# A change to a kernel

A Trainium2 kernel in raw Bass. Each change is traced through the code before it is run; then its result is given, and at the end why.

## The inputs

From the reference program:

~~~python
kernel_name = 'mk_conv_attn_hybrid_d2_conv_nchw512_r4_a742fb'
~~~

The reference program's inputs, by name, type and shape:

~~~text
x: float32 [4, 128, 16, 16]
L0_conv_gn_g: float32 [128]
L0_conv_gn_b: float32 [128]
L0_conv_pin_w: float32 [128, 128]
L0_conv_pin_b: float32 [128]
L0_conv_ln1_g: float32 [128]
L0_conv_ln1_b: float32 [128]
L0_conv_vproj_w: float32 [128, 128]
L0_conv_vproj_b: float32 [128]
L0_conv_mvp_w: float32 [128, 128]
L0_conv_mvp_b: float32 [128]
L0_conv_soff_w: float32 [128, 128]
L0_conv_soff_b: float32 [128]
L0_conv_attw_w: float32 [128, 64]
L0_conv_attw_b: float32 [64]
L0_conv_mop_w: float32 [128, 128]
L0_conv_mop_b: float32 [128]
L0_conv_dout_w: float32 [128, 128]
L0_conv_dout_b: float32 [128]
L0_conv_ln3_g: float32 [128]
L0_conv_ln3_b: float32 [128]
L0_conv_geglu_w: float32 [128, 1024]
L0_conv_geglu_b: float32 [1024]
L0_conv_dense_w: float32 [512, 128]
L0_conv_dense_b: float32 [128]
L0_conv_pout_w: float32 [128, 128]
L0_conv_pout_b: float32 [128]
L1_attn_wq: float32 [128, 128]
L1_attn_wk: float32 [128, 128]
L1_attn_wv: float32 [128, 128]
L1_attn_wproj: float32 [128, 128]
L1_ffn_gate_weight: float32 [16, 128]
L1_ffn_w1: float32 [16, 512, 128]
L1_ffn_w2: float32 [16, 128, 512]
~~~

## The kernel

This version passes the check below. Parts that the changes do not touch are left out, as marked.

~~~python
from contextlib import ExitStack
import concourse.bass as bass
from concourse import mybir
ALU = mybir.AluOpType
ACT = mybir.ActivationFunctionType
AX_X = mybir.AxisListType.X
F32 = mybir.dt.float32
BF16 = mybir.dt.bfloat16
F32R = mybir.dt.float32r
U32 = mybir.dt.uint32
I32 = mybir.dt.int32
P = 128
B, C, HW = 4, 128, 256
T = B * HW
TILES = T // P
HALF = T // 2
NH, DH, NP = 8, 16, 8
HP = NH * NP
GROUPS = 8
# ... lines 20 to 26 stand in the diff
EPS = 1e-5
ROUND = 1.5 * 2 ** 23
def columns(**widths):
    at, where = 0, {}
    for name, n in widths.items():
        where[name] = (at, at + n)
# ... lines 33 to 43 stand in the diff
        def sem(name):
            return ctx.enter_context(nc.semaphore(name))
        ps = ctx.enter_context(nc.psum_tensor("ps", [P, 8, 512], F32))
        ones_mean = sb("ones_mean", [P, P])
        ident = sb("ident", [P, P])
# ... lines 49 to 55 left out
        own_i = sb("own_i", [P, E, E], I32)
        own_f = sb("own_f", [P, E, E])
        eps_c = sb("eps_c", [P, 1])
# ... lines 59 to 70 stand in the diff
        arena = sb("arena", [P, E * FT * P])
        w2_sb = arena[:, :].rearrange("f (n d) -> f n d", d=P)
        def W(name):
            a, b = WAT[name]
            return w_sb[:, a:b]
# ... lines 76 to 81 left out
        def tok(name):
            return sb(name, [P, TILES, C])
        x_sb = sb("x_sb", [P, T])
# ... lines 85 to 87 left out
        q_c = sb("q_c", [P, T])
# ... lines 89 to 92 left out
        gelu_g = sb("gelu_g", [P, 2, HALF])
        ff = sb("ff", [P, GE, T])
        x1_k = tok("x1_k")
        z1 = q_c
# ... lines 97 to 120 left out
        proj = sb("proj", [P, TILES, 3 * HP])
# ... lines 122 to 132 left out
        wk3 = sb("wk3", [P, TILES, HP, NK])
        terms_t = sb("terms_t", [P, 2, T], BF16)
        val = sb("val", [P, B, NH, NK, DH])
        n_val = B * NH * NK * DH
        hot_words = 2 * NP * HALF // 2
        hot = arena[:, 0:hot_words].bitcast(BF16).rearrange("r (u p b q) -> r u p b q", u=2, p=NP, b=B)
        val_p = [arena[:, hot_words + i * n_val // 2:hot_words + (i + 1) * n_val // 2].bitcast(BF16).rearrange(
            "r (b h k d) -> r b h k d", b=B, h=NH, k=NK) for i in range(PARTS)]
        at_r = hot_words + PARTS * n_val // 2
        val_r = arena[:, at_r:at_r + n_val].rearrange("r (b h k d) -> r b h k d", b=B, h=NH, k=NK)
# ... lines 143 to 158 stand in the diff
        top = sb("top", [P, TILES, 8])
        top_i = sb("top_i", [P, TILES, 8], U32)
        top_f = sb("top_f", [P, TILES, TOPK])
# ... lines 162 to 167 left out
        gap = sb("gap", [P, TILES])
# ... lines 169 to 172 left out
        route = sb("route", [P, TILES, E])
        route_t = val[0:E, :, :, :, :].rearrange("e b h k d -> e (b h k d)")[:, 0:T]
        cnt = sb("cnt", [P, E])
# ... lines 176 to 183 stand in the diff
        h_col = sb("h_col", [P, 2, FT, E])
        y_mean = sb("y_mean", [E, P])
# ... lines 186 to 192 stand in the diff
        gn_moments, gn_grouped, gn_varied, gn_stded, xn_ready = sems(
            "gn_moments gn_grouped gn_varied gn_stded xn_ready")
        pin_mm, t0_ready, fuse_mm, fuse_ready = sems("pin_mm t0_ready fuse_mm fuse_ready")
        lns = {n: {k: sem(f"{n}_{k}") for k in ("var", "std", "rstd", "norm", "turned", "out")}
               for n in ("ln1", "ln3", "lna", "lnf")}
        proj_mm, proj_ready, val_mm, val_ready, val_p0, val_r1, val_p1 = sems(
            "proj_mm proj_ready val_mm val_ready val_p0 val_r1 val_p1")
        logit_sub, logit_exp, x_abs, hat_x_ready, rest_ready, y_abs, hat_y_ready = sems(
            "logit_sub logit_exp x_abs hat_x_ready rest_ready y_abs hat_y_ready")
        terms_ready, terms_mm, terms_t_ready, wk3_ready = sems("terms_ready terms_mm terms_t_ready wk3_ready")
        dist_mm, hot_ready, g_ready, g_free, prod_free = sems("dist_mm hot_ready g_ready g_free prod_free")
        msda_mm, msda_c_ready, out_mm, t1_ready, t1_mm, t1_c_ready = sems(
# ... lines 205 to 214 stand in the diff
            "lg_mm gap_ready e2_ready route_ready rt_mm route_t_ready cnt_mm")
        z2_parted, w1h_ready, w1_parted, mb_mm, xm_ready, h_mm, h_used = sems(
            "z2_parted w1h_ready w1_parted mb_mm xm_ready h_mm h_used")
        hmean_ready, hcol_ready, y_mm, y_ready, moe_mm, y_out_ready = sems(
            "hmean_ready hcol_ready y_mm y_ready moe_mm y_out_ready")
        def half(t, h):
            return t[:, h * HALF:(h + 1) * HALF]
        def four(t, h):
            return t[:, 4 * h:4 * h + 4, :].rearrange("k t c -> k (t c)")
        def rows4(t):
# ... lines 225 to 231 stand in the diff
            a = WAT["attw"][1]
            for b in range(B):
                sp.dma_start(x_sb[:, b * HW:(b + 1) * HW], x[b]).then_inc(ld_x[b], 16)
            sp.dma_start(v_sb[:, :], vectors).then_inc(ld_v, 16)
# ... lines 236 to 244 stand in the diff
            sp.dma_start(w2_sb, w2_t).then_inc(ld_w2, 16)
            with sp.Fori(0, E // 2 - 1) as i:
                for n in range(2):
                    sp.wait_ge(w1_parted, 2 * i + n + 1)
                    sp.dma_start(w1_sb[:, n, :], w1_t[bass.ds(2 * i + 2 + n, 1)].rearrange("e d f -> (e d) f")).then_inc(
                        ld_w1[n], 16)
            for h in range(2):
                sp.wait_ge(y_out_ready, h + 1)
                sp.dma_start(out[2 * h:2 * h + 2].rearrange("b c l -> c b l"),
                             half(y_out, h).rearrange("c (b l) -> c b l", b=2)).then_inc(stored, 16)
# ... lines 255 to 271 stand in the diff
                                    base=0, pattern=[[-1, P]], channel_multiplier=1).then_inc(consts, 1)
            nc.gpsimd.iota(row_i[:, :], pattern=[[0, 1]], base=0, channel_multiplier=1).then_inc(consts, 1)
            nc.gpsimd.iota(expert_i[:, :], pattern=[[1, E]], base=0, channel_multiplier=0).then_inc(consts, 1)
# ... lines 275 to 277 left out
            s3 = sel[:, :, :, :].rearrange("k h p j -> k (h p) j")
            nc.gpsimd.iota(s3, pattern=[[0, 4 * NP], [-2, P]], base=0, channel_multiplier=0,
                           allow_small_or_imprecise_dtypes=True).then_inc(sel_ready, 1)
            for k, (op, fill) in enumerate([(ALU.is_equal, 0.0), (ALU.not_equal, 1.0), (ALU.not_equal, 1.0)]):
# ... lines 282 to 301 stand in the diff
                nc.gpsimd.tensor_copy(half(z2_h, h).bitcast(F32R), half(z2, h)).then_inc(z2_parted, 1)
            for h in range(2):
                pool.wait_ge(z2_parted, h + 1)
                nc.gpsimd.tensor_tensor(half(z2_l, h), half(z2, h), half(z2_h, h), ALU.subtract).then_inc(z2_parted, 1)
            with pool.Fori(0, E // 2) as i:
                for n in range(2):
                    pool.wait_ge(ld_w1[n], 16 * i + 16)
                    pool.wait_ge(h_mm, 2 * FT * i + FT * n + FT)
                    nc.gpsimd.tensor_tensor(w1_h[:, n, :], w1_sb[:, n, :],
                                            one_c[:, 0:1].to_broadcast([P, F]), ALU.mult).then_inc(w1h_ready, 1)
# ... lines 312 to 316 left out
        def _(act):
            def ln_std_of(s):
                for h in range(2):
                    act.wait_ge(s["var"], h + 1)
                    nc.scalar.activation(ln_std[:, 4 * h:4 * h + 4], ln_mv[:, 4 * h:4 * h + 4, 1], ACT.Sqrt,
                                         bias=eps_c[:, 0:1]).then_inc(s["std"], 1)
            def ln_out(s, bank, dst, gain=1.0, bias=0.0):
                for h in range(2):
                    act.wait_ge(s["turned"], 4 * (h + 1))
                    nc.scalar.activation(half(dst, h), ps[:, bank + h, :], ACT.Identity,
                                         scale=gain, bias=bias).then_inc(s["out"], 1)
# ... lines 328 to 343 left out
            for k in range(NK):
                nc.scalar.activation(hat_y[:, k, :, :], y_rest[:, :, :], ACT.Abs,
                                     bias=shift_c[:, k:k + 1]).then_inc(y_abs, 1)
            for k in range(NK):
                act.wait_ge(y_abs, k + 1)
                nc.scalar.activation(hat_y[:, k, :, :], hat_y[:, k, :, :], ACT.Relu,
                                     scale=-1.0, bias=1.0).then_inc(hat_y_ready, 1)
# ... lines 351 to 354 left out
            def one_hots(i, u):
                act.wait_ge(g_ready, 4 * i + 2 * u + 1)
                for c in range(NP // 2):
                    act.wait_ge(dist_mm, 8 * i + 4 * u + c + 1)
                    nc.scalar.activation(hot[:, u, 2 * c:2 * c + 2, :, :],
                                         ps[:, 2 * (c % 2):2 * (c % 2) + 2, :].rearrange("r p (b q) -> r p b q", b=B),
                                         ACT.Relu, scale=-1.0, bias=one_less_sq[:, 0:1]).then_inc(hot_ready, 1)
# ... lines 362 to 364 left out
            for h in range(2):
                act.wait_ge(msda_mm, 4 * (h + 1))
                nc.scalar.activation(half(msda_c, h), ps[:, h, :], ACT.Copy).then_inc(msda_c_ready, 1)
            ln_std_of(lns["ln3"])
            ln_out(lns["ln3"], 4, hn, V("ln3_g"), V("ln3_b"))
            n = 0
            for j in range(GE):
                for h in range(2):
# ... lines 373 to 375 left out
                    nc.scalar.activation(gelu_g[:, n % 2, :], ps[:, n % 2, :], ACT.Gelu,
                                         bias=V("geglu_b", GE + j)).then_inc(gelu_ready, 1)
                    n += 1
            for h in range(2):
                act.wait_ge(t1_mm, 4 * (h + 1))
# ... lines 381 to 398 stand in the diff
            ln_std_of(lns["lnf"])
            ln_out(lns["lnf"], 2, z2)
            for h in range(2):
                act.wait_ge(x2_mm, 4 * (h + 1))
                nc.scalar.activation(half(x2_c, h), ps[:, 6 + h, :], ACT.Copy).then_inc(x2_c_ready, 1)
            act.wait_ge(gap_ready, 1)
            nc.scalar.activation(e2[:, :], gap[:, :], ACT.Exp).then_inc(e2_ready, 1)
            with act.Fori(0, E // 2) as i:
                for n in range(2):
                    for f in range(FT):
                        act.wait_ge(h_mm, 2 * FT * i + FT * n + f + 1 + H_CREDIT)
# ... lines 410 to 413 left out
                        act.wait_ge(h_used, 2 * FT * i + FT * n + f + 1 + FREE_CREDIT)
        @block.vector
        def _(dve):
            count = [0]
            def link(ins):
                count[0] += 1
                ins.then_inc(dve_step, 1)
                dve.wait_ge(dve_step, count[0])
            def ln_stats(s, src, h):
                for t in range(4 * h, 4 * h + 4):
                    ins = nc.vector.bn_stats(ln_st[:, t, :], src[:, t, :])
                link(ins)
                for t in range(4 * h, 4 * h + 4):
                    ins = nc.vector.bn_aggr(ln_mv[:, t, :], ln_st[:, t, :])
# ... lines 428 to 442 left out
            for b in range(B):
                dve.wait_ge(ld_x[b], 16)
                ins = nc.vector.bn_stats(gn_st[:, b, :], x_sb[:, b * HW:(b + 1) * HW])
            link(ins)
            for b in range(B):
                ins = nc.vector.bn_aggr(gn_mv[:, b, :], gn_st[:, b, :])
# ... lines 449 to 461 left out
            for b in range(B):
                cols = slice(b * HW, (b + 1) * HW)
                nc.vector.tensor_scalar(xn[:, cols], x_sb[:, cols], gn_scale[:, b:b + 1], gn_shift[:, b:b + 1],
                                        ALU.mult, ALU.add).then_inc(xn_ready, 1)
            for n, name in enumerate(("vproj_b", "mop_b", "dense_b")):
                nc.vector.tensor_scalar(bias_c[:, n, :], ones_mean[:, :], float(P), V(name),
                                        ALU.mult, ALU.mult).then_inc(dve_consts, 1)
            dve.wait_ge(ld_r, 16)
            for h in range(2):
                dve.wait_ge(pin_mm, 4 * (h + 1))
                nc.vector.tensor_tensor(t0_k[:, 4 * h:4 * h + 4, :], psum4(h), rows4(R("pin_b")), ALU.add).then_inc(t0_ready, 1)
                dve.wait_ge(t0_ready, h + 1)
                ln_stats(lns["ln1"], t0_k, h)
            dve.wait_ge(consts, CONSTS)
            nc.vector.tensor_copy(ident_b[:, :], ident[:, :])
            nc.vector.tensor_copy(expert_f[:, :], expert_i[:, :])
            nc.vector.tensor_scalar(own_f[:, :, :], own_i[:, :, :], 0.0, None, ALU.is_equal)
            link(nc.vector.tensor_copy(row_f[:, :], row_i[:, :]))
# ... lines 480 to 485 stand in the diff
            nc.vector.tensor_tensor(b_val[:, :], ps[:, 4, 256:384], R("mvp_b"), ALU.add).then_inc(fuse_ready, 1)
            nc.vector.tensor_tensor(b_out[:, :], ps[:, 4, 384:512], R("dout_b"), ALU.add).then_inc(fuse_ready, 1)
            nc.vector.tensor_copy(w_dp[:, :, :], psum4(5)).then_inc(fuse_ready, 1)
            nc.vector.tensor_tensor(b_dp[:, :], ps[:, 6, 0:128], R("pout_b"), ALU.add).then_inc(fuse_ready, 1)
            for t in range(TILES):
                dve.wait_ge(proj_mm, 2 * (t // 2) + 2)
                nc.vector.tensor_tensor(proj[:, t, :], ps[:, 4 + t // 2, 256 * (t % 2):256 * (t % 2) + 3 * HP],
                                        r_sb[:, RAT["soff_b"][0]:RAT["attw_b"][1]], ALU.add).then_inc(proj_ready, 1)
            dve.wait_ge(proj_ready, TILES)
            link(nc.vector.tensor_scalar(y_half[:, :, :], proj[:, :, HP:2 * HP], 0.5, (HW - 3) / 4, ALU.mult, ALU.add))
            link(nc.vector.tensor_scalar(y_half[:, :, :], y_half[:, :, :], 0.0, float(HW // 2 - 1), ALU.max, ALU.min))
            link(nc.vector.tensor_scalar(pair[:, :, :], y_half[:, :, :], ROUND, -ROUND, ALU.add, ALU.add))
# ... lines 498 to 558 left out
            for h in range(2):
                nc.vector.tensor_tensor(t0_k[:, 4 * h:4 * h + 4, :], t0_k[:, 4 * h:4 * h + 4, :], rows4(b_out[:, :]),
                                        ALU.add).then_inc(t0_ready, 1)
            for h in range(2):
                dve.wait_ge(out_mm, 4 * (h + 1))
                dve.wait_ge(t0_ready, 3 + h)
                nc.vector.tensor_tensor(t1_k[:, 4 * h:4 * h + 4, :], psum4(2 + h), t0_k[:, 4 * h:4 * h + 4, :],
                                        ALU.add).then_inc(t1_ready, 1)
# ... lines 567 to 570 left out
            for j in range(GE):
                for h in range(2):
                    dve.wait_ge(gelu_ready, n + 1)
                    dve.wait_ge(lin_mm, n + 1)
                    nc.vector.scalar_tensor_tensor(out=half(ff[:, j, :], h), in0=ps[:, 2 + n % 2, :],
                                                   scalar=V("geglu_b", j), in1=gelu_g[:, n % 2, :],
                                                   op0=ALU.add, op1=ALU.mult).then_inc(ff_ready, 1)
                    n += 1
            for h in range(2):
                dve.wait_ge(x1_mm, 4 * (h + 1))
                nc.vector.tensor_tensor(x1_k[:, 4 * h:4 * h + 4, :], psum4(4 + h), rows4(b_dp[:, :]), ALU.add).then_inc(x1_ready, 1)
# ... lines 582 to 621 stand in the diff
                                        ALU.add).then_inc(x2_ready, 1)
                dve.wait_ge(x2_ready, h + 1)
                ln_stats(lns["lnf"], x2_k, h)
            ln_apply(lns["lnf"], x2_k)
            dve.wait_ge(lg_mm, 1)
            link(nc.vector.tensor_copy(lg[:, :, :], ps[:, 4, 0:TILES * E].rearrange("t (n e) -> t n e", e=E)))
            for t in range(TILES):
                ins = nc.vector.max(top[:, t, :], lg[:, t, :])
            link(ins)
            nc.vector.tensor_tensor(gap[:, :], top[:, :, 1], top[:, :, 0], ALU.subtract).then_inc(gap_ready, 1)
            for t in range(TILES):
                ins = nc.vector.max_index(top_i[:, t, :], top[:, t, :], lg[:, t, :])
            link(ins)
            link(nc.vector.tensor_copy(top_f[:, :, :], top_i[:, :, 0:TOPK]))
            ex = expert_f[:, :].unsqueeze(1).to_broadcast([P, TILES, E])
# ... lines 637 to 643 stand in the diff
            nc.vector.memset(lmax[:, 0:1], 0.0).then_inc(h_mm, H_CREDIT)
            nc.vector.memset(lmax[:, 1:2], 0.0).then_inc(h_used, FREE_CREDIT)
            nc.vector.memset(lmax[:, 2:3], 0.0).then_inc(y_mm, Y_CREDIT)
            def masked(e, n):
                dve.wait_ge(h_mm, FT * e + FT)
                for h in range(2):
                    dve.wait_ge(mb_mm, 2 * e + h + 1)
                    nc.vector.tensor_tensor(half(xm_h[:, n, :], h), half(z2_h, h), ps[:, h, :], ALU.mult)
                    nc.vector.tensor_tensor(half(xm_l[:, n, :], h), half(z2_l, h), ps[:, h, :],
                                            ALU.mult).then_inc(xm_ready, 1)
            def means(e, n):
                dve.wait_ge(h_used, FT * e + FT + FREE_CREDIT)
                dve.wait_ge(y_mm, e + 1)
                nc.vector.tensor_scalar(h_mean[:, n, :], h_sum[:, bass.ds(e, 1), :].rearrange("p e f -> p (e f)"),
                                        inv_cnt[:, bass.ds(e, 1)], None, ALU.mult).then_inc(hmean_ready, 1)
                dve.wait_ge(hmean_ready, e + 1)
                nc.vector.tensor_tensor(h_col[:, n, :, :], h_mean[:, n, :].unsqueeze(2).to_broadcast([P, FT, E]),
                                        own_f[:, bass.ds(e, 1), :].to_broadcast([P, FT, E]),
                                        ALU.mult).then_inc(hcol_ready, 1)
# ... lines 663 to 696 left out
        def _(pe):
# ... lines 698 to 702 left out
            def tile_of(bank, t):
                return ps[:, bank + t // 4, P * (t % 4):P * (t % 4) + P]
# ... lines 705 to 714 left out
                nc.tensor.matmul(ps[:, 5, j * P:(j + 1) * P], W("denseT")[:, j * P:(j + 1) * P], W("pout"))
# ... lines 716 to 721 left out
            nc.tensor.matmul(ps[:, 6, 0:128], bias_c[:, 2, :], W("pout")).then_inc(fuse_mm, 1)
# ... lines 723 to 747 left out
            def distances(i, u, c):
                pe.wait_ge(hot_ready, 8 * i + 4 * u + c + 1)
                for p in (2 * c, 2 * c + 1):
                    ins = nc.tensor.matmul(ps[:, 2 * (c % 2) + p % 2, :],
# ... lines 752 to 755 left out
            def gather(i, u, b):
# ... lines 757 to 760 left out
                for p in range(NP):
                    for s in range(PARTS):
                        rhs = val_p[s][:, b, bass.ds(i, 1), :, :].rearrange("r h k d -> r (h k d)")
                        ins = nc.tensor.matmul(ps[:, 4 + b, p * NK * DH:(p + 1) * NK * DH], hot[:, u, p, b, :], rhs,
# ... lines 765 to 795 left out
            for t in range(TILES):
                pe.wait_ge(t1_ready, t // 4 + 1)
                nc.tensor.transpose(tile_of(6, t), t1_k[:, t, :], ident[:, :]).then_inc(t1_mm, 1)
            turn(lns["ln3"], 4)
            n = 0
            geglu = W("geglu")
            for j in range(GE):
                for h in range(2):
                    pe.wait_ge(lns["ln3"]["out"], h + 1)
                    if n >= 2:
                        pe.wait_ge(gelu_ready, n - 1)
                    nc.tensor.matmul(ps[:, n % 2, :], geglu[:, (GE + j) * P:(GE + j + 1) * P], half(hn, h)).then_inc(gate_mm, 1)
                    if n >= 2:
                        pe.wait_ge(ff_ready, n - 1)
                    nc.tensor.matmul(ps[:, 2 + n % 2, :], geglu[:, j * P:(j + 1) * P], half(hn, h)).then_inc(lin_mm, 1)
                    n += 1
            for t in range(TILES):
                cols = slice(t * P, (t + 1) * P)
                nc.tensor.matmul(tile_of(4, t), x_sb[:, cols], ident[:, :], start=True, stop=False)
                pe.wait_ge(t1_c_ready, t // 4 + 1)
                nc.tensor.matmul(tile_of(4, t), t1_c[:, cols], W("pout"), start=False, stop=False)
                for j in range(GE):
                    pe.wait_ge(ff_ready, 2 * j + t // 4 + 1)
# ... lines 819 to 875 stand in the diff
            attend(B - 2, 0, False)
            attend(B - 1, 1, True)
            pe.wait_ge(o_ready, B + 1)
            for t in range(TILES):
                nc.tensor.transpose(tile_of(4, t), o_tok[:, t, :, :].rearrange("q h d -> q (h d)"),
                                    ident[:, :]).then_inc(ot_mm, 1)
            for t in range(TILES):
                pe.wait_ge(o_c_ready, t // 4 + 1)
                nc.tensor.matmul(tile_of(0, t), o_c[:, t * P:(t + 1) * P], W("wproj")).then_inc(ap_mm, 1)
            turn(lns["lnf"], 2)
            for t in range(TILES):
                pe.wait_ge(x2_ready, t // 4 + 1)
                nc.tensor.transpose(tile_of(6, t), x2_k[:, t, :], ident[:, :]).then_inc(x2_mm, 1)
            for t in range(TILES):
                pe.wait_ge(lns["lnf"]["out"], t // 4 + 1)
# ... lines 891 to 897 stand in the diff
            pe.wait_ge(x2_c_ready, 2)
            for t in range(TILES):
                ins = nc.tensor.matmul(ps[:, 7, 0:E], ones_mean[:, :], chosen[:, t, :], start=(t == 0), stop=(t == TILES - 1))
            ins.then_inc(cnt_mm, 1)
            nc.tensor.matmul(ps[0:E, 6, 0:P], zero_c[:, :], ident[:, :], start=True, stop=False, skip_group_check=True)
            def choose(e):
                for h in range(2):
                    if not (isinstance(e, int) and e == 0):
                        pe.wait_ge(xm_ready, 2 * e + h - 1)
                    nc.tensor.matmul(ps[:, h, :], ident_b[:, bass.ds(e, 1)].to_broadcast([P, P]),
                                     half(chosen_t, h)).then_inc(mb_mm, 1)
            def hidden(e, n):
                pe.wait_ge(w1_parted, e + 1)
                pe.wait_ge(xm_ready, 2 * e + 2)
                for f in range(FT):
                    pe.wait_ge(h_used, FT * e + f + 1)
                    c = 2 + 2 * (f % 2)
                    cols = slice(f * P, (f + 1) * P)
                    for h in range(2):
# ... lines 917 to 919 left out
                        ins = nc.tensor.matmul(o, w1_l[:, n, cols], half(xm_h[:, n, :], h), start=False, stop=True)
                    ins.then_inc(h_mm, 1)
            def mean_out(e, n):
                pe.wait_ge(hcol_ready, e + 1)
                for f in range(FT):
                    ins = nc.tensor.matmul(ps[0:E, 6, 0:P], h_col[:, n, f, :],
# ... lines 926 to 947 left out
            for t in range(TILES):
                nc.tensor.transpose(ps[0:E, t // 4, P * (t % 4):P * (t % 4) + P], route[:, t, :],
                                    ident[:, :]).then_inc(rt_mm, 1)
# ... lines 951 to 954 left out
            pe.wait_ge(h_used, E * FT + FREE_CREDIT)
            for h in range(2):
                nc.tensor.matmul(ps[:, 2 + h, :], y_mean[:, :], half(route_t, h)).then_inc(moe_mm, 1)
def kernel(**inputs):
    import numpy as np
    import concourse.bacc as bacc
    from concourse.bass_utils import run_bass_kernel_spmd as run
# ... lines 962 to 973 stand in the diff
    arrays = dict(
        x=a["x"].reshape(B, C, HW),
# ... lines 976 to 983 stand in the diff
    nc = bacc.Bacc("TRN2", target_bir_lowering=False, num_devices=1)
    feeds, args = {}, []
    for name, v in arrays.items():
        v = np.ascontiguousarray(v)
        feeds[f"in_{name}"] = v
        args.append(nc.dram_tensor(f"in_{name}", v.shape, F32, kind="ExternalInput").ap())
    out = nc.dram_tensor("out", (B, C, HW), F32, kind="ExternalOutput").ap()
    build(nc, *args, out)
    r = run(nc, [feeds], core_ids=[0])
    return r.results[0]["out"].reshape(B, C, 16, 16)
~~~

## The check

Each version is built for the chip and then run in the instruction-level simulator with its race detector on. The run must end, and the outputs must be finite and agree with the reference within bounds. A version can fail by a data race, a semaphore race, a deadlock, NaN or inf, wrong values, a read of memory that it has not written, or a refusal by the build. The simulator fills memory that was never written with NaN and refuses most reads of bytes that still belong to an earlier tile.

## Change 1, to the kernel above

~~~diff
--- before.py
+++ after.py
@@ -20,7 +20,9 @@
 NK = 3
 PARTS = 3
 AH, AD = 8, 16
-AD1 = AD + 1
+HROWS = 64
+SPLIT = 3 * AD
+PAIRS = AH // 2
 E, TOPK, F = 16, 2, 512
 FT = F // P
 GE = 4
@@ -33,11 +35,11 @@
         at += n
     return where, at
 WAT, WTOTAL = columns(pin=C, vprojT=C, mvp=C, soff=2 * HP, attw=HP, mopT=C, dout=C,
-                      geglu=2 * GE * P, denseT=GE * P, pout=C, wv=C, wproj=C, gate=E)
+                      geglu=2 * GE * P, denseT=GE * P, pout=C, wq=AH * HROWS, wk=AH * HROWS, wv=C, wproj=C, gate=E)
 VAT, VTOTAL = columns(gn_g=1, gn_b=1, ln1_g=1, ln1_b=1, vproj_b=1, mop_b=1,
                       ln3_g=1, ln3_b=1, geglu_b=2 * GE, dense_b=1)
 RAT, RTOTAL = columns(mvp_b=C, soff_b=2 * HP, attw_b=HP, pin_b=C, dout_b=C, pout_b=C)
-def build(nc, x, weights, vectors, rows, wq_t, wk_t, w1_t, w2_t, out):
+def build(nc, x, weights, vectors, rows, w1_t, w2_t, out):
     with ExitStack() as ctx:
         def sb(name, shape, dt=F32):
             return ctx.enter_context(nc.sbuf_tensor(name, shape, dt))
@@ -59,12 +61,15 @@
         one_c = sb("one_c", [P, 1])
         zero_c = sb("zero_c", [P, E])
         shift_c = sb("shift_c", [P, NK])
+        row_groups = sb("row_groups", [P, 2, 4])
+        row_group = sb("row_group", [P, 4])
+        raw_by = sb("raw_by", [P, 2])
+        high_by = sb("high_by", [P, 2])
+        pick = sb("pick", [AH, AH], F32R)
         sel = sb("sel", [P, 4, NP, P], BF16)
         w_sb = sb("w_sb", [P, WTOTAL])
         v_sb = sb("v_sb", [P, VTOTAL])
         r_sb = sb("r_sb", [P, RTOTAL])
-        wq_sb = sb("wq_sb", [P, AH, 32])
-        wk_sb = sb("wk_sb", [P, AH, 32])
         w1_sb = sb("w1_sb", [P, 2, F])
         w1_h = sb("w1_h", [P, 2, F], F32R)
         w1_l = sb("w1_l", [P, 2, F], F32R)
@@ -143,16 +148,17 @@
         prod = hat_y[:, :, :, :].rearrange("q k t r -> q (k t r)").rearrange(
             "q (s b n d) -> q s b n d", s=2, b=2, d=DH)
         msda = sb("msda", [P, TILES, NH, DH])
-        qp = ff[:, 0:2, :]
-        kp = ff[:, 2:4, :]
-        qb = gelu_g[:, :, :].rearrange("c s (g t) -> c s g t", g=2)
-        kb = x_sb[:, :].rearrange("c (s g t) -> c s g t", s=2, g=2)
-        v_tok = sb("v_tok", [P, TILES, AH, AD1])
-        nmax = sb("nmax", [P, 4, 2])
-        prob = proj[:, :, :].rearrange("q t n -> q (t n)")[:, 0:2 * 2 * HW].rearrange(
-            "q (s t k) -> q s t k", s=2, t=2)
-        prob_t = wk3[:, :, :, :].rearrange("q t n k -> q (t n k)")[:, 0:2 * 4 * P].rearrange(
-            "k (s a q) -> k s a q", s=2, a=4)
+        xm_h = sb("xm_h", [P, 2, T], F32R)
+        xm_l = sb("xm_l", [P, 2, T], F32R)
+        qkp = [t[:, :, :].rearrange("c s (n t) -> c s n t", n=PAIRS) for t in (xm_h, xm_l)]
+        v_k = sel[:, :, :, :].rearrange("k h p j -> k (h p j)").bitcast(F32)[:, 0:T].rearrange(
+            "k (t c) -> k t c", c=C)
+        v_wide = ff[:, :, :].rearrange("k a t -> k (a t)").rearrange("k (s t h c) -> k s t h c", s=2, t=2, h=AH)
+        nmax = sb("nmax", [P, 2, AH])
+        nmax_t = sb("nmax_t", [AH, 2, HW], F32R)
+        prob_t = wk3[:, :, :, :].rearrange("q t n k -> q (t n k)")[:, 0:2 * 2 * HW].rearrange(
+            "k (s c) -> k s c", s=2)
+        o_raw = proj[:, :, :].rearrange("q t n -> q (t n)")[:, 0:2 * HW]
         inv_sum = sb("inv_sum", [P, 2, AH])
         o_tok = msda
         lg = sb("lg", [P, TILES, E])
@@ -176,8 +182,6 @@
         inv_cnt = sb("inv_cnt", [P, E])
         z2_h = nrm[:, :, :].rearrange("c t k -> c (t k)")
         z2_l = t0_k[:, :, :].rearrange("c t k -> c (t k)")
-        xm_h = sb("xm_h", [P, 2, T], F32R)
-        xm_l = sb("xm_l", [P, 2, T], F32R)
         silu_junk = y_half[:, :, :].bitcast(BF16).rearrange("f a b -> f (a b)")
         h_sum = sb("h_sum", [P, E, FT])
         h_mean = sb("h_mean", [P, 2, FT])
@@ -186,7 +190,7 @@
         def sems(names):
             return [sem(n) for n in names.split()]
         ld_x = [sem(f"ld_x{b}") for b in range(B)]
-        ld_v, ld_r, ld_wa, ld_wb, ld_qk, ld_w2 = sems("ld_v ld_r ld_wa ld_wb ld_qk ld_w2")
+        ld_v, ld_r, ld_wa, ld_wb, ld_w2 = sems("ld_v ld_r ld_wa ld_wb ld_w2")
         ld_w1 = sems("ld_w1_even ld_w1_odd")
         stored, pool_step, dve_step, consts, sel_ready, dve_consts = sems(
             "stored pool_step dve_step consts sel_ready dve_consts")
@@ -205,10 +209,11 @@
             "msda_mm msda_c_ready out_mm t1_ready t1_mm t1_c_ready")
         gate_mm, lin_mm, gelu_ready, ff_ready, x1_mm, x1_ready = sems(
             "gate_mm lin_mm gelu_ready ff_ready x1_mm x1_ready")
-        q_mm, k_mm, q_ready, k_ready, v_mm, v_ready, qb_ready = sems(
-            "q_mm k_mm q_ready k_ready v_mm v_ready qb_ready")
-        sc_mm, nmax_ready, prob_ready, pt_mm, pt_ready, pv_mm = sems(
-            "sc_mm nmax_ready prob_ready pt_mm pt_ready pv_mm")
+        qk_mm, high_ready, qk_ready, v_mm, v_ready, v_zeroed, v_placed = sems(
+            "qk_mm high_ready qk_ready v_mm v_ready v_zeroed v_placed")
+        sc_mm, nmax_ready, nt_mm, nmax_t_ready, st_mm, prob_ready, pv_mm = sems(
+            "sc_mm nmax_ready nt_mm nmax_t_ready st_mm prob_ready pv_mm")
+        o_raw_ready, turn_mm = sems("o_raw_ready turn_mm")
         inv_ready, o_ready, ot_mm, o_c_ready, ap_mm, x2_ready, x2_mm, x2_c_ready = sems(
             "inv_ready o_ready ot_mm o_c_ready ap_mm x2_ready x2_mm x2_c_ready")
         lg_mm, gap_ready, e2_ready, route_ready, rt_mm, route_t_ready, cnt_mm = sems(
@@ -225,7 +230,7 @@
             return t.unsqueeze(1).to_broadcast([P, 4, P])
         def psum4(bank):
             return ps[:, bank, :].rearrange("k (t c) -> k t c", t=4)
-        HOT_CREDIT, G_CREDIT, FREE_CREDIT, H_CREDIT, Y_CREDIT = 2, 3, 2, 2 * FT, 2
+        HOT_CREDIT, G_CREDIT, FREE_CREDIT, H_CREDIT, Y_CREDIT, O_CREDIT = 2, 3, 2, 2 * FT, 2, 1
         block = ctx.enter_context(nc.Block())
         @block.sync
         def _(sp):
@@ -236,9 +241,6 @@
             sp.dma_start(w_sb[:, 0:a], weights[:, 0:a]).then_inc(ld_wa, 16)
             sp.dma_start(r_sb[:, :], rows.to_broadcast([P, RTOTAL])).then_inc(ld_r, 16)
             sp.dma_start(w_sb[:, a:], weights[:, a:]).then_inc(ld_wb, 16)
-            sp.wait_ge(pool_step, 2)
-            sp.dma_start(wq_sb[:, :, 0:AD], wq_t).then_inc(ld_qk, 16)
-            sp.dma_start(wk_sb[:, :, 0:AD], wk_t).then_inc(ld_qk, 16)
             for n in range(2):
                 sp.dma_start(w1_sb[:, n, :], w1_t[n]).then_inc(ld_w1[n], 16)
             sp.wait_ge(g_ready, 4 * NH + G_CREDIT)
@@ -255,17 +257,15 @@
             sp.wait_ge(stored, 32)
         @block.gpsimd
         def _(pool):
-            nc.gpsimd.memset(wq_sb[:, :, :], 0.0).then_inc(pool_step, 1)
-            nc.gpsimd.memset(wk_sb[:, :, :], 0.0).then_inc(pool_step, 1)
             nc.gpsimd.memset(one_c[:, :], 1.0)
             nc.gpsimd.memset(ident[:, :], 0.0).then_inc(pool_step, 1)
             nc.gpsimd.memset(group_mean[:, :], GROUPS / C).then_inc(pool_step, 1)
-            pool.wait_ge(pool_step, 4)
+            pool.wait_ge(pool_step, 2)
             gm = group_mean[:, :].rearrange("c (g i) -> c g i", g=GROUPS)
             per = C // GROUPS
             nc.gpsimd.affine_select(out=gm, in_=gm, compare_op=ALU.is_ge, fill=0.0, base=0,
                                     pattern=[[-per, GROUPS], [0, per]], channel_multiplier=1).then_inc(pool_step, 1)
-            pool.wait_ge(pool_step, 5)
+            pool.wait_ge(pool_step, 3)
             nc.gpsimd.affine_select(out=gm, in_=gm, compare_op=ALU.is_ge, fill=0.0, base=per - 1,
                                     pattern=[[per, GROUPS], [0, per]], channel_multiplier=-1).then_inc(consts, 1)
             nc.gpsimd.affine_select(out=ident[:, :], in_=ident[:, :], compare_op=ALU.not_equal, fill=1.0,
@@ -282,20 +282,26 @@
                 pool.wait_ge(sel_ready, k + 1)
                 nc.gpsimd.affine_select(out=sel[:, :, :, :], in_=sel[:, :, :, :], compare_op=op, fill=fill, base=-NP * k,
                                         pattern=[[-32, 4], [-1, NP], [0, P]], channel_multiplier=1).then_inc(sel_ready, 1)
-            nc.gpsimd.memset(v_tok[:, :, :, :], 1.0).then_inc(pool_step, 1)
-            def stage(b, slot):
-                nc.gpsimd.tensor_tensor(qb[:, slot, :, :], qp[:, :, bass.ds(b * HW, HW)],
-                                        one_c[:, 0:1].unsqueeze(2).to_broadcast([P, 2, HW]), ALU.mult)
-                nc.gpsimd.tensor_tensor(kb[:, slot, :, :], kp[:, :, bass.ds(b * HW, HW)],
-                                        one_c[:, 0:1].unsqueeze(2).to_broadcast([P, 2, HW]), ALU.mult).then_inc(qb_ready, 1)
-            pool.wait_ge(q_ready, 4)
-            pool.wait_ge(k_ready, 4)
-            stage(0, 0)
-            stage(1, 1)
+            pool.wait_ge(x1_mm, TILES)
+            for slot in range(2):
+                nc.gpsimd.memset(v_wide[:, slot, :, :, :], 0.0).then_inc(v_zeroed, 1)
+                pool.wait_ge(v_zeroed, slot + 1)
+                for i in range(4):
+                    nc.gpsimd.memset(v_wide[:, slot, :, i::4, 32 * i + AD:32 * i + AD + 1], 1.0)
+            def place_values(b, slot):
+                for i in range(4):
+                    ins = nc.gpsimd.tensor_tensor(
+                        v_wide[:, slot, :, i::4, 32 * i:32 * i + AD],
+                        v_k[:, bass.ds(2 * b, 2), :].rearrange("k t (h d) -> k t h d", h=AH)[:, :, i::4, :],
+                        one_c[:, 0:1].unsqueeze(2).unsqueeze(3).to_broadcast([P, 2, 2, AD]), ALU.mult)
+                ins.then_inc(v_placed, 1)
+            pool.wait_ge(v_ready, 2)
+            place_values(0, 0)
+            place_values(1, 1)
             with pool.Fori(1, B // 2) as i:
                 for n in range(2):
-                    pool.wait_ge(sc_mm, 2 * AH * i + AH * n - AH)
-                    stage(2 * i + n, n)
+                    pool.wait_ge(pv_mm, 2 * AH * i + AH * n - AH + FREE_CREDIT)
+                    place_values(2 * i + n, n)
             nc.gpsimd.memset(chosen_b[:, :, :], 0.0).then_inc(pool_step, 1)
             for h in range(2):
                 pool.wait_ge(lns["lnf"]["out"], h + 1)
@@ -381,18 +387,35 @@
                 nc.scalar.activation(half(t1_c, h), ps[:, 6 + h, :], ACT.Copy).then_inc(t1_c_ready, 1)
             ln_std_of(lns["lna"])
             ln_out(lns["lna"], 6, z1)
+            def high_parts(b, slot, n):
+                act.wait_ge(qk_mm, 4 * b + n + 1)
+                q_or_k, pairs = n // 2, slice(2 * (n % 2), 2 * (n % 2) + 2)
+                nc.scalar.activation(qkp[q_or_k][:, slot, pairs, :],
+                                     ps[:, 6 + n % 2, :].rearrange("c (n t) -> c n t", n=2), ACT.Identity,
+                                     scale=high_by[:, q_or_k:q_or_k + 1]).then_inc(high_ready, 1)
+            def exp_scores(b, h):
+                act.wait_ge(st_mm, AH * b + h + 1)
+                act.wait_ge(pv_mm, AH * b + h + 1)
+                nc.scalar.activation(prob_t[:, h % 2, :], ps[:, 2 + h % 2, :], ACT.Exp).then_inc(prob_ready, 1)
+            def attend(b, slot, last):
+                for h in range(AH):
+                    exp_scores(b, h)
+                    if h in (0, 1) and not last:
+                        for n in (2 * h, 2 * h + 1):
+                            high_parts(b + 1, 1 - slot, n)
+                act.wait_ge(pv_mm, AH * b + AH + FREE_CREDIT)
+                nc.scalar.activation(o_raw, ps[:, 4, :], ACT.Copy).then_inc(o_raw_ready, 1)
+            act.wait_ge(dve_consts, 6)
             for n in range(4):
-                act.wait_ge(q_mm, n + 1)
-                if n == 0:
-                    act.wait_ge(x1_mm, TILES)
-                nc.scalar.activation(half(qp[:, n % 2, :], n // 2), ps[:, n, :], ACT.Copy,
-                                     scale=AD ** -0.5).then_inc(q_ready, 1)
-            with act.Fori(0, B) as b:
-                for h in range(AH):
-                    act.wait_ge(nmax_ready, AH * b + h + 1)
-                    for qt in range(2):
-                        nc.scalar.activation(prob[:, h % 2, qt, :], ps[:, h % 4, qt * HW:(qt + 1) * HW], ACT.Exp,
-                                             bias=nmax[:, h % 4, qt:qt + 1]).then_inc(prob_ready, 1)
+                high_parts(0, 0, n)
+            for h in range(2):
+                act.wait_ge(v_mm, 4 * (h + 1))
+                nc.scalar.activation(v_k[:, 4 * h:4 * h + 4, :].rearrange("k t c -> k (t c)"), ps[:, 2 + h, :], ACT.Copy).then_inc(v_ready, 1)
+            with act.Fori(0, B // 2 - 1) as i:
+                attend(2 * i, 0, False)
+                attend(2 * i + 1, 1, False)
+            attend(B - 2, 0, False)
+            attend(B - 1, 1, True)
             for h in range(2):
                 act.wait_ge(ot_mm, 4 * (h + 1))
                 nc.scalar.activation(half(o_c, h), ps[:, 4 + h, :], ACT.Copy).then_inc(o_c_ready, 1)
@@ -480,6 +503,14 @@
             link(nc.vector.tensor_tensor(one_less_sq[:, :], row_f[:, :], row_f[:, :], ALU.mult))
             nc.vector.tensor_scalar(one_less_sq[:, :], one_less_sq[:, :], -1.0, 1.0, ALU.mult, ALU.add).then_inc(dve_consts, 1)
             ln_apply(lns["ln1"], t0_k)
+            link(nc.vector.tensor_reduce(row_groups[:, :, :], ident[:, :].rearrange("p (u g i) -> p u g i", u=2, g=4),
+                                         AX_X, ALU.add))
+            link(nc.vector.tensor_tensor(row_group[:, :], row_groups[:, 0, :], row_groups[:, 1, :], ALU.add))
+            for n, scale in enumerate((AD ** -0.5, 1.0)):
+                low = row_group[:, n + 1:n + 2]
+                nc.vector.tensor_scalar(raw_by[:, n:n + 1], low, scale, None, ALU.mult)
+                nc.vector.tensor_scalar(high_by[:, n:n + 1], low, -2.0 * scale, scale, ALU.mult, ALU.add)
+            nc.vector.tensor_copy(pick[:, :], ident[0:AH, 0:AH]).then_inc(dve_consts, 1)
             dve.wait_ge(fuse_mm, 1)
             nc.vector.tensor_copy(w_val[:, :], ps[:, 4, 0:128]).then_inc(fuse_ready, 1)
             nc.vector.tensor_copy(w_out[:, :], ps[:, 4, 128:256]).then_inc(fuse_ready, 1)
@@ -582,40 +613,49 @@
                 dve.wait_ge(x1_ready, h + 1)
                 ln_stats(lns["lna"], x1_k, h)
             ln_apply(lns["lna"], x1_k)
-            for n in range(4):
-                dve.wait_ge(k_mm, n + 1)
-                nc.vector.tensor_copy(half(kp[:, n % 2, :], n // 2), ps[:, 4 + n, :]).then_inc(k_ready, 1)
-            dve.wait_ge(pool_step, 6)
-            for h in range(2):
-                dve.wait_ge(v_mm, 4 * (h + 1))
-                nc.vector.tensor_copy(v_tok[:, 4 * h:4 * h + 4, :, 0:AD],
-                                      ps[:, h, :].rearrange("t (k h d) -> t k h d", k=4, h=AH)).then_inc(v_ready, 1)
-            nc.vector.memset(gap[:, 4:5], 0.0).then_inc(o_ready, 1)
+            nc.vector.memset(gap[:, 4:5], 0.0).then_inc(prob_ready, FREE_CREDIT)
+            nc.vector.memset(gap[:, 5:6], 0.0).then_inc(pv_mm, FREE_CREDIT)
+            nc.vector.memset(gap[:, 6:7], 0.0).then_inc(o_raw_ready, O_CREDIT)
+            nc.vector.memset(gap[:, 7:8], 0.0).then_inc(o_ready, O_CREDIT)
+            def parts(b, slot, n):
+                dve.wait_ge(high_ready, 4 * b + n + 1)
+                q_or_k, pairs = n // 2, slice(2 * (n % 2), 2 * (n % 2) + 2)
+                to = qkp[q_or_k][:, slot, pairs, :]
+                nc.vector.scalar_tensor_tensor(out=to, in0=ps[:, 6 + n % 2, :].rearrange("c (n t) -> c n t", n=2),
+                                               scalar=raw_by[:, q_or_k:q_or_k + 1], in1=to.bitcast(F32),
+                                               op0=ALU.mult, op1=ALU.add).then_inc(qk_ready, 1)
             def row_max(b, h):
                 dve.wait_ge(sc_mm, AH * b + h + 1)
-                nc.vector.tensor_reduce(nmax[:, h % 4, :], ps[:, h % 4, :].rearrange("q (t k) -> q t k", t=2),
+                nc.vector.tensor_reduce(nmax[:, :, h], ps[:, h % 2, :].rearrange("q (t k) -> q t k", t=2),
                                         AX_X, ALU.max, negate=True).then_inc(nmax_ready, 1)
-            def attend(b, last):
-                for h in range(AH):
-                    dve.wait_ge(pt_mm, AH * b + h + 1)
-                    nc.vector.tensor_copy(prob_t[:, h % 2, :, :],
-                                          ps[:, 4 + h % 2, :].rearrange("k (a q) -> k a q", a=4)).then_inc(pt_ready, 1)
-                    if h + 2 < AH:
-                        row_max(b, h + 2)
-                    elif not last:
-                        row_max(b + 1, h + 2 - AH)
-                dve.wait_ge(pv_mm, AH * b + AH)
-                o_ps = ps[:, 6, 0:2 * AH * AD1].rearrange("q (t h d) -> q t h d", t=2, h=AH)
+            def max_rows(b, slot):
+                dve.wait_ge(nt_mm, b + 1)
+                nc.vector.tensor_copy(nmax_t[:, slot, :], ps[0:AH, 0, 0:HW]).then_inc(nmax_t_ready, 1)
+            def attend(b, slot, last):
+                if not last:
+                    for n in range(4):
+                        parts(b + 1, 1 - slot, n)
+                    for h in range(AH):
+                        row_max(b + 1, h)
+                    max_rows(b + 1, 1 - slot)
+                dve.wait_ge(turn_mm, b + 1)
+                o_ps = ps[:, 5, :].rearrange("q (t h c) -> q t h c", t=2, h=AH)
                 nc.vector.reciprocal(inv_sum[:, :, :], o_ps[:, :, :, AD]).then_inc(inv_ready, 1)
                 dve.wait_ge(inv_ready, b + 1)
                 nc.vector.tensor_tensor(o_tok[:, bass.ds(2 * b, 2), :, :], o_ps[:, :, :, 0:AD],
                                         inv_sum[:, :, :].unsqueeze(3).to_broadcast([P, 2, AH, AD]),
                                         ALU.mult).then_inc(o_ready, 1)
-            row_max(0, 0)
-            row_max(0, 1)
-            with dve.Fori(0, B - 1) as b:
-                attend(b, False)
-            attend(B - 1, True)
+            dve.wait_ge(dve_consts, 6)
+            for n in range(4):
+                parts(0, 0, n)
+            for h in range(AH):
+                row_max(0, h)
+            max_rows(0, 0)
+            with dve.Fori(0, B // 2 - 1) as i:
+                attend(2 * i, 0, False)
+                attend(2 * i + 1, 1, False)
+            attend(B - 2, 0, False)
+            attend(B - 1, 1, True)
             for h in range(2):
                 dve.wait_ge(ap_mm, 4 * (h + 1))
                 nc.vector.tensor_tensor(x2_k[:, 4 * h:4 * h + 4, :], psum4(h), x1_k[:, 4 * h:4 * h + 4, :],
@@ -637,7 +677,7 @@
             nc.vector.tensor_tensor(oh1[:, :, :], ex, top_f[:, :, 0:1].to_broadcast([P, TILES, E]), ALU.is_equal)
             link(nc.vector.tensor_tensor(oh2[:, :, :], ex, top_f[:, :, 1:2].to_broadcast([P, TILES, E]), ALU.is_equal))
             link(nc.vector.tensor_tensor(chosen[:, :, :], oh1[:, :, :], oh2[:, :, :], ALU.add))
-            dve.wait_ge(pool_step, 7)
+            dve.wait_ge(pool_step, 4)
             nc.vector.tensor_copy(chosen_b[:, :, 0:E], chosen[:, :, :]).then_inc(route_ready, 1)
             dve.wait_ge(rt_mm, TILES)
             nc.vector.tensor_copy(chosen_t[:, :], ps[:, 5, :].bitcast(BF16)).then_inc(route_t_ready, 1)
@@ -819,57 +859,91 @@
                     ins = nc.tensor.matmul(tile_of(4, t), ff[:, j, cols], w_dp[:, j, :], start=False, stop=(j == GE - 1))
                 ins.then_inc(x1_mm, 1)
             turn(lns["lna"], 6)
-            pe.wait_ge(ld_qk, 32)
-            for w, bank, done in ((wq_sb, 0, q_mm), (wk_sb, 4, k_mm)):
-                for n in range(4):
-                    g, h = n % 2, n // 2
-                    pe.wait_ge(lns["lna"]["out"], 2 if bank else h + 1)
-                    nc.tensor.matmul(ps[:, bank + n, :], w[:, 4 * g:4 * g + 4, :].rearrange("c h d -> c (h d)"),
-                                     half(z1, h)).then_inc(done, 1)
-            for t in range(TILES):
-                pe.wait_ge(q_ready, t // 4 + 1)
-                nc.tensor.matmul(tile_of(0, t), z1[:, t * P:(t + 1) * P], W("wv")).then_inc(v_mm, 1)
+            def project(b, n):
+                if not (isinstance(b, int) and b == 0 and n < 2):
+                    pe.wait_ge(qk_ready, 4 * b + n - 1)
+                w = W(("wq", "wk")[n // 2])
+                for j in range(2):
+                    at_w = (2 * (n % 2) + j) * P
+                    ins = nc.tensor.matmul(ps[:, 6 + n % 2, j * HW:(j + 1) * HW], w[:, at_w:at_w + P],
+                                           z1[:, bass.ds(b * HW, HW)])
+                ins.then_inc(qk_mm, 1)
+            def head(slot, q_or_k, h):
+                r = HROWS * (h % 2)
+                return qkp[q_or_k][r:r + SPLIT, slot, h // 2, :]
             def scores(b, slot, h):
-                r = 32 * (h % 4)
                 if h == 0:
-                    pe.wait_ge(qb_ready, b + 1)
+                    pe.wait_ge(qk_ready, 4 * b + 4)
+                if h == 0 and not (isinstance(b, int) and b == 0):
+                    pe.wait_ge(nmax_t_ready, b)
+                if h >= 2:
+                    pe.wait_ge(nmax_ready, AH * b + h - 1)
                 for t in range(2):
-                    ins = nc.tensor.matmul(ps[:, h % 4, t * HW:(t + 1) * HW], qb[r:r + AD, slot, h // 4, t * P:(t + 1) * P],
-                                           kb[r:r + AD, slot, h // 4, :])
+                    ins = nc.tensor.matmul(ps[:, h % 2, t * HW:(t + 1) * HW], head(slot, 0, h)[:, t * P:(t + 1) * P],
+                                           head(slot, 1, h))
                 ins.then_inc(sc_mm, 1)
-            def turn_probs(b, h):
-                pe.wait_ge(prob_ready, 2 * AH * b + 2 * (h + 1))
-                for a in range(4):
-                    kt, qt = a // 2, a % 2
-                    ins = nc.tensor.transpose(ps[:, 4 + h % 2, a * P:(a + 1) * P],
-                                              prob[:, h % 2, qt, kt * P:(kt + 1) * P], ident[:, :])
-                ins.then_inc(pt_mm, 1)
-            def weigh_values(b, h):
-                pe.wait_ge(pt_ready, AH * b + h + 1)
+            def turn_max(b):
+                pe.wait_ge(nmax_ready, AH * b + AH)
+                for t in range(2):
+                    ins = nc.tensor.transpose(ps[0:AH, 0, t * P:(t + 1) * P], nmax[:, t, :], ident[:, :])
+                ins.then_inc(nt_mm, 1)
+            def scores_t(b, slot, h):
                 if h == 0:
-                    pe.wait_ge(o_ready, b + 1)
-                for qt in range(2):
-                    at_o = (qt * AH + h) * AD1
-                    for kt in range(2):
-                        ins = nc.tensor.matmul(ps[:, 6, at_o:at_o + AD1], prob_t[:, h % 2, 2 * kt + qt, :],
-                                               v_tok[:, bass.ds(2 * b + kt, 1), h, :].rearrange("k t d -> k (t d)"),
-                                               start=(kt == 0), stop=(kt == 1))
+                    pe.wait_ge(nmax_t_ready, b + 1)
+                pe.wait_ge(prob_ready, AH * b + h + 1)
+                for t in range(2):
+                    o = ps[:, 2 + h % 2, t * HW:(t + 1) * HW]
+                    nc.tensor.matmul(o, pick[:, h:h + 1].to_broadcast([AH, P]), nmax_t[:, slot, :], start=True, stop=False)
+                    ins = nc.tensor.matmul(o, head(slot, 1, h)[:, t * P:(t + 1) * P], head(slot, 0, h), start=False, stop=True)
+                ins.then_inc(st_mm, 1)
+            def weigh_values(b, slot, h):
+                pe.wait_ge(prob_ready, AH * b + h + 1 + FREE_CREDIT)
+                if h == 0:
+                    pe.wait_ge(v_placed, b + 1)
+                    pe.wait_ge(o_raw_ready, b + O_CREDIT)
+                for t in range(2):
+                    ins = nc.tensor.matmul(ps[:, 4, (h // 4) * HW:(h // 4 + 1) * HW], v_wide[:, slot, t, h, :],
+                                           prob_t[:, h % 2, t * HW:(t + 1) * HW],
+                                           start=(h % 4 == 0 and t == 0), stop=(h % 4 == 3 and t == 1))
                 ins.then_inc(pv_mm, 1)
+            def turn_out(b):
+                pe.wait_ge(o_raw_ready, b + 1 + O_CREDIT)
+                pe.wait_ge(o_ready, b + O_CREDIT)
+                for t in range(2):
+                    for g in range(2):
+                        at_t = (2 * t + g) * P
+                        ins = nc.tensor.transpose(ps[:, 5, at_t:at_t + P],
+                                                  o_raw[:, g * HW + t * P:g * HW + (t + 1) * P], ident[:, :])
+                ins.then_inc(turn_mm, 1)
             def attend(b, slot, last):
                 for h in range(AH):
-                    turn_probs(b, h)
+                    if not last:
+                        if h < 2:
+                            project(b + 1, 2 * h)
+                            project(b + 1, 2 * h + 1)
+                        elif h < 6:
+                            scores(b + 1, 1 - slot, 2 * h - 4)
+                            scores(b + 1, 1 - slot, 2 * h - 3)
+                        elif h == 6:
+                            turn_max(b + 1)
+                    weigh_values(b, slot, h)
                     if h + 2 < AH:
-                        scores(b, slot, h + 2)
+                        scores_t(b, slot, h + 2)
                     elif not last:
-                        scores(b + 1, 1 - slot, h + 2 - AH)
-                    if h > 0:
-                        weigh_values(b, h - 1)
-                weigh_values(b, AH - 1)
+                        scores_t(b + 1, 1 - slot, h + 2 - AH)
+                turn_out(b)
+            for n in range(4):
+                project(0, n)
+            for t in range(TILES):
+                pe.wait_ge(lns["lna"]["out"], t // 4 + 1)
+                nc.tensor.matmul(tile_of(2, t), z1[:, t * P:(t + 1) * P], W("wv")).then_inc(v_mm, 1)
+            pe.wait_ge(dve_consts, 6)
+            for h in range(AH):
+                scores(0, 0, h)
+            turn_max(0)
             pe.wait_ge(v_ready, 2)
-            pe.wait_ge(q_ready, 4)
-            pe.wait_ge(k_ready, 4)
-            scores(0, 0, 0)
-            scores(0, 0, 1)
+            scores_t(0, 0, 0)
+            scores_t(0, 0, 1)
             with pe.Fori(0, B // 2 - 1) as i:
                 attend(2 * i, 0, False)
                 attend(2 * i + 1, 1, False)
@@ -891,7 +965,7 @@
                 ins = nc.tensor.matmul(ps[:, 4, t * E:(t + 1) * E], z2[:, t * P:(t + 1) * P], W("gate"))
             ins.then_inc(lg_mm, 1)
             pe.wait_ge(route_ready, 1)
-            pe.wait_ge(pool_step, 7)
+            pe.wait_ge(pool_step, 4)
             for t in range(TILES):
                 nc.tensor.transpose(ps[:, 5, 64 * t:64 * t + 64].bitcast(BF16), chosen_b[:, t, :],
                                     ident_b[:, :]).then_inc(rt_mm, 1)
@@ -962,12 +1036,15 @@
     a = {n: np.asarray(v) for n, v in inputs.items()}
     def L(n):
         return a["L0_conv_" + n]
+    def thrice(w):
+        heads = w.T.reshape(C, AH, AD)
+        return np.concatenate([heads] * 3 + [np.zeros_like(heads)], axis=2).reshape(C, AH * HROWS)
     soff_w = L("soff_w").reshape(C, HP, 2).transpose(0, 2, 1).reshape(C, 2 * HP)
     soff_b = L("soff_b").reshape(HP, 2).transpose(1, 0).reshape(2 * HP)
     parts = dict(pin=L("pin_w"), vprojT=L("vproj_w").T, mvp=L("mvp_w"), soff=soff_w, attw=L("attw_w"),
                  mopT=L("mop_w").T, dout=L("dout_w"), geglu=L("geglu_w"),
                  denseT=L("dense_w").T,
-                 pout=L("pout_w"), wv=a["L1_attn_wv"].T, wproj=a["L1_attn_wproj"].T, gate=a["L1_ffn_gate_weight"].T)
+                 pout=L("pout_w"), wq=thrice(a["L1_attn_wq"]), wk=thrice(a["L1_attn_wk"]), wv=a["L1_attn_wv"].T, wproj=a["L1_attn_wproj"].T, gate=a["L1_ffn_gate_weight"].T)
     vecs = {n: L(n).reshape(-1, P).T for n in VAT}
     rows = dict(mvp_b=L("mvp_b"), soff_b=soff_b, attw_b=L("attw_b"), pin_b=L("pin_b"), dout_b=L("dout_b"),
                 pout_b=L("pout_b"))
@@ -976,8 +1053,6 @@
         weights=np.concatenate([parts[n] for n in WAT], axis=1),
         vectors=np.concatenate([vecs[n] for n in VAT], axis=1),
         rows=np.concatenate([rows[n] for n in RAT]).reshape(1, RTOTAL),
-        wq_t=a["L1_attn_wq"].T.reshape(C, AH, AD),
-        wk_t=a["L1_attn_wk"].T.reshape(C, AH, AD),
         w1_t=a["L1_ffn_w1"].transpose(0, 2, 1),
         w2_t=a["L1_ffn_w2"].transpose(2, 0, 1).reshape(FT, P, E, C).transpose(1, 2, 0, 3).reshape(P, E * FT, C),
     )
~~~

### Trace

1. The hunks in order.
 - Constants: AD1 goes; HROWS=64, SPLIT=48, PAIRS=4 come.
 - WAT gains wq and wk, 512 columns each; the separate wq_t and wk_t arguments go.
 - SBUF: row_groups, row_group, raw_by, high_by and pick are added; wq_sb and wk_sb go.
 - xm_h and xm_l move up and double as qkp; v_k aliases sel, v_wide aliases ff, prob_t aliases wk3, o_raw aliases proj.
 - Semaphores: the qk_mm to turn_mm family replaces q_mm to pt_mm; O_CREDIT=1; ld_qk goes.
 - Sync: the two wq/wk loads go.
 - Pool: pool_step counts shift by two, then v_wide is zeroed and filled.
 - ACT: high_parts, exp_scores, v_k copies, o_raw.
 - DVE: row-group masks, parts, row_max, max_rows, credits, normalisation.
 - PE: project, scores, turn_max, scores_t, weigh_values, turn_out.
 - Host: thrice() triplicates each head.

2. Space. Added per partition: w_sb 4096, nmax_t 2048, nmax +32, small tiles 96, in all 6272 bytes. Removed: wq_sb and wk_sb 2048, v_tok 8·8·17·4 = 4352, in all 6400. The sum shrinks.

3. Alias sizes. qkp: 2·1024 per tensor, as 2 slots × 4 pairs × 256. v_wide: ff has 4·1024 = 4096 = 2·2·8·128. v_k: 4096 bf16 are 2048 words, 1024 taken. prob_t takes 1024 of wk3's 1536; o_raw takes 512 of proj's 1536. All fit.

4. Do the masks give a correct split? row_group[p,g] is 1 where (p mod 64)//16 == g. For q, low is group 1: high_by is +0.25 elsewhere and -0.25 there, raw_by is 0.25 there and 0 elsewhere. After `parts` the groups hold hi, lo, hi. For k, low is group 2: hi, hi, lo. The 48-row product is hi·hi + lo·hi + hi·lo, which is the intended score. Group 3 is not read, since SPLIT is 48.

5. Output layout. Head h puts d at row 32·(h%4)+d of column block h//4 in bank 4, its sum at row +16. turn_out sends block (g,t) to column (2t+g)·128 of bank 5; o_ps reads t·256 + h·32 + c, the same place. Closed.

6. Pool counts. The pool_step increments are ident and group_mean (2), the first affine_select (3), chosen_b (4). The waits are for 2, 3, 4. Zeroing of ff waits `x1_mm, TILES`, after the last ff read on PE. The ones go to column 32i+16 and the values to 32i..32i+15, disjoint, both after v_zeroed. Closed.

7. Steady-state credits. exp_scores for b=0, h=0 needs pv_mm 1 with credit 2 given; h=2 needs 3, one real weigh_values. scores_t h=2 needs prob_ready 3, one exp. weigh_values h=0 needs prob_ready 3 and o_raw_ready b+1; at b=1 that is 2, one real copy. place_values(2) needs pv_mm 8+2=10, eight real, all of batch 0. For batch 2 the slot 0 of qkp is rewritten after qk_mm 9, issued by PE after every scores_t of batch 0. The last trip `attend(B-1, 1, True)` skips the next batch's work in all three engines. No cycle appears.

8. Now the start of the PE section. Removed with the old projection loop was:
 `pe.wait_ge(lns["lna"]["out"], 2 if bank else h + 1)`.
 The new order on PE is `turn(lns["lna"], 6)`, then `for n in range(4): project(0, n)`, and only then the v loop with `pe.wait_ge(lns["lna"]["out"], t // 4 + 1)`.
 Question: what holds project(0,0) until z1 exists? In project the only wait is
 `if not (isinstance(b, int) and b == 0 and n < 2): pe.wait_ge(qk_ready, 4 * b + n - 1)`.
 For b=0, n=0 and n=1 the condition is false, so there is no wait at all. The matmul then reads `z1[:, bass.ds(0, 256)]` and writes `ps[:, 6, ...]`, then `ps[:, 7, ...]` for n=1.

9. Who writes z1? ACT, in `ln_out(lns["lna"], 6, z1)`: it waits `s["turned"]` for 4 and 8, reads `ps[:, 6, :]` and `ps[:, 7, :]`, writes `half(z1, 0)` and `half(z1, 1)`, and increments "out". The PE transposes of turn raise "turned"; nothing PE waits on afterwards is raised by that ACT read or write. So two pairs are unordered: ACT's write of z1 columns 0:256 against PE's read, and ACT's read of banks 6 and 7 against PE's overwrite of them.

10. Could turn itself, whose body is left out, wait for "out"? After `turn(lns["ln3"], 4)` the geglu loop waits `lns["ln3"]["out"]` itself, and after `turn(lns["lnf"], 2)` the gate loop waits `lns["lnf"]["out"]` itself. The out of a turn is made after its transposes, so the printed pattern places that wait with the consumer. Here the consumer has none.

11. Could a later chain close it? project(0,2) waits qk_ready 1, which needs high_parts on ACT, itself after ln_out in ACT's program; that orders n=2 onward, not n=0 and n=1. The v loop's wait is also later than the two matmuls. The Trainium skill says engines run in parallel and synchronise only through semaphores, and that a PE write and a ScalarE read of one PSUM bank and quadrant at once raise a collision. The access stays open on both memories.

12. Remaining places, briefly. scores_t puts an 8-row matmul at row 0 and a 48-row one at row 64 into one bank for odd h; the skill warns about different row tiles in one bank, yet this is met later. dve_consts 6 depends partly on unprinted increments. F32R operands are written as F32R by ACT or DVE, and v_k's overwrite of sel follows v_mm on PE.

13. Forecast. The missing wait on "out" before project(0,0) and project(0,1) comes on every schedule and before every other doubt. The race detector should report ACT against PE on z1 or on banks 6 and 7. Values would be stale too, but the unordered access is met first.

Verdict before the run: it fails with a data race (chance of passing: 4 in 100).

### Result

The version failed with a data race.

~~~text
RaceCondition: Single-core race (core 0)
READ(q_c) without proper synchronization with prior op WRITE(q_c) which is Activation instruction #101, but this READ is only synchronized with Activation instructions through #100.
Prior Instruction I-335 : ACT Activation wait:S[lna_turned]>=4 out=[dt.float32@q_c_set:[[1024, 128], [1, 512]]] in=[dt.float32@ps_set+3072:[[4096, 128], [1, 512]], 0, 1, 0] func=ActivationFunctionType.Identity  update:S[lna_out]++1
Current Instruction I-2374 :  PE Matmult out=[dt.float32@ps_set+3072:[[4096, 128], [1, 256]]] in=[dt.float32@q_c_set:[[1024, 128], [1, 256]], dt.float32@w_sb_set+2496:[[3792, 128], [1, 128]]] start_tensor_calc=True stop_tensor_calc=True tile_size=(128, 128) tile_position=(0, 0) 
~~~

## Trying a fix

Steps 8 and 9 found it. PE instruction I-2374 is `project(0, 0)`, reading `q_c` (`z1`) and writing bank 6, offset 3072; I-335 is the first-half `ln_out` write. Its `lna_out` is awaited too late. Half 0 needs count 1; bank 7, used at n=1, needs count 2.

~~~diff
--- before.py
+++ after.py
@@ -934,4 +934,5 @@
                 turn_out(b)
             for n in range(4):
+                pe.wait_ge(lns["lna"]["out"], min(n + 1, 2))
                 project(0, n)
             for t in range(TILES):
~~~

Count 1 orders `project(0, 0)` after the ACT write of the first half of `z1` and its read of bank 6; count 2 does the same for the second half and bank 7, and covers every later `project`. ACT raises both counts after the transposes already issued, so no cycle arises. Still open are `dve_consts` reaching 6, which rests partly on left-out lines, and the two row tiles that `scores_t` puts into one bank for odd heads. Chance of passing: 71 in 100.

The patched version passed the check.

The pass confirms that waiting for `lna_out` 1 and 2 before the first two projections is enough for the check; the patched version was not run on a chip. It cures the fault and adds no more order than needed: `project(0, 0)` may still start before the second half of `z1` is out. The same wait in the v loop is now redundant. The run also settles the forecast's open count: `dve_consts` reaches 6.

## Why change 1 failed

The deciding rule comes from the Trainium skill: engines synchronise only through semaphores, and a PE write and a ScalarE read in the same bank and quadrant at the same time raise an error. In the passing kernel the removed wait `2 if bank else h + 1` held each q matmul until its half of z1 was written, and the k matmuls until both halves were written and banks 6 and 7 read out. A chip would be exposed too (not run).

The trace in hindsight. Steps 8 to 11 decided it, and step 8 found the skipped wait. Step 9 is false in "nothing PE waits on afterwards is raised by that ACT read or write": the v loop waits on `lns["lna"]["out"]` afterwards, though only after the four `project` calls, as steps 8 and 11 say.

Step 10 rested on the left-out body of `turn`; the message settles that no wait there covered the reported write. Step 12 leaned on unprinted `dve_consts` increments, and the patched version's pass shows that the count is reached.

The doubt in step 12 about two row tiles, 8 rows at 0 and 48 rows at 64, in one bank for odd h stands unchanged in the patched version. The simulator pass leaves it open for the chip. The bank 6 and 7 half of the race is not named by the message.

To carry over. When a rewritten loop replaces one that waited on a producer, check the first trips that a condition exempts from waiting: where another engine writes the operand that such a trip reads, or still uses the memory that it overwrites, some earlier wait must order the two, directly or through a chain of waits.
